# A change to a kernel

A Trainium2 kernel in raw Bass. Each change is traced through the code before it is run; then its result is given, and at the end why.

## The inputs

From the reference program:

~~~python
kernel_name = 'mk_seq_preln_d2_jaxref_r4_a28b4e'
~~~

The reference program's inputs, by name, type and shape:

~~~text
L0_attn_x: float32 [8, 512, 256]
L0_attn_Wqkv: float32 [768, 256]
L0_attn_bqkv: float32 [768]
L0_attn_Wproj: float32 [256, 256]
L0_attn_bproj: float32 [256]
L0_ffn_gate_w: float32 [256, 8]
L0_ffn_w1: float32 [8, 256, 1024]
L0_ffn_b1: float32 [8, 1024]
L0_ffn_w2: float32 [8, 1024, 256]
L0_ffn_b2: float32 [8, 256]
L1_attn_W_Q: float32 [16, 256, 1]
L1_attn_W_K: float32 [16, 256, 1]
L1_attn_W_V: float32 [16, 256, 64]
L1_attn_W_O: float32 [256, 64, 16]
L1_attn_ln1_w: float32 [256]
L1_attn_ln1_b: float32 [256]
L1_attn_ln2_w: float32 [256]
L1_attn_ln2_b: float32 [256]
L1_attn_W1: float32 [256, 1024]
L1_attn_b1: float32 [1024]
L1_attn_W2: float32 [1024, 256]
L1_attn_b2: float32 [256]
L1_ffn_router_w: float32 [256, 64]
L1_ffn_router_b: float32 [64]
L1_ffn_w1: float32 [64, 256, 64]
L1_ffn_b1: float32 [64, 64]
L1_ffn_w2: float32 [64, 64, 256]
L1_ffn_b2: float32 [64, 256]
L1_ffn_sw1: float32 [2, 256, 512]
L1_ffn_sb1: float32 [2, 512]
L1_ffn_sw2: float32 [2, 512, 256]
L1_ffn_sb2: float32 [2, 256]
~~~

## The kernel

This version passes the check below. Parts that the changes do not touch are left out, as marked.

~~~python
from contextlib import ExitStack
import numpy as np
import concourse.bass as bass
from concourse import mybir
F32 = mybir.dt.float32
F32R = mybir.dt.float32r
BF16 = mybir.dt.bfloat16
I32 = mybir.dt.int32
U32 = mybir.dt.uint32
ALU = mybir.AluOpType
ACT = mybir.ActivationFunctionType
AX = mybir.AxisListType
P = 128
B, S, D = 8, 512, 256
TOKENS = B * S
NT = TOKENS // P
TB = S // P
KC = D // P
# ... lines 19 to 23 left out
class Signal:
    def __init__(self, ctx, nc, name, per_turn=0, base=0):
        self.sem = ctx.enter_context(nc.semaphore(name))
        self.name, self.per_turn, self.base, self.n = name, per_turn, base, 0
    def tick(self, amount=1):
        self.n += amount
        return amount
    def at(self, count, turn=None):
        return (0 if turn is None else turn * self.per_turn) + (self.base + count)
# ... lines 33 to 40 left out
def rsqrt_refine(pool, step, turn, guess, half, tmp, three_halves):
    for _ in range(3):
# ... lines 43 to 46 left out
        pool.tensor_tensor(tmp, three_halves, tmp, ALU.subtract).then_inc(step.sem, step.tick())
# ... lines 48 to 50 left out
def attention0_phase(nc, g, t):
    W3 = 3 * D
    with ExitStack() as ctx:
        def sb(name, shape, dt=F32):
            return ctx.enter_context(nc.sbuf_tensor("a0_" + name, shape, dt))
        def ps(name, shape=(P, 512), dt=F32):
            return ctx.enter_context(nc.psum_tensor("a0_" + name, list(shape), dt))
        def sig(name, per_turn=0):
            return Signal(ctx, nc, "a0_" + name, per_turn)
# ... lines 60 to 75 left out
        turned = sb("turned", [P, 2, H0, DH0])
# ... lines 77 to 126 left out
        loaded, w_split = sig("loaded"), sig("w_split")
# ... lines 128 to 146 left out
        g.spent = range(loaded.sem.num, proj_added.sem.num + 1)
# ... lines 148 to 156 left out
        def stack_tile(engine, n, m, turned, straight, step, done, turn):
# ... lines 158 to 172 left out
            engine.tensor_tensor(qk[:, n], straight[:, :], turned[:, :], ALU.add).then_inc(step.sem, step.tick())
            engine.wait_ge(step.sem, step.at(step.n, turn))
            engine.tensor_tensor(q_stack[m][:, n, :, 2 * DH0:3 * DH0], qk[:, n, 0], q_stack[m][:, n, :, 0:DH0],
                                 ALU.subtract).then_inc(done.sem, done.tick())
            engine.tensor_tensor(k_stack[m][:, n, :, DH0:2 * DH0], qk[:, n, 1], k_stack[m][:, n, :, 0:DH0],
                                 ALU.subtract).then_inc(done.sem, done.tick())
# ... lines 179 to 182 left out
        def _(sp):
# ... lines 184 to 192 left out
            ):
                sp.dma_start(dst, src).then_inc(loaded.sem, loaded.tick(16))
# ... lines 195 to 202 left out
            for j in range(2):
                rows = slice(j * HALF, (j + 1) * HALF)
                for u in range(2):
                    cut = slice(u * HALF, (u + 1) * HALF)
                    sp.dma_start(const_raw[rows, 0, u, :], t["ident"][cut, :]).then_inc(const_loaded.sem, const_loaded.tick(16))
# ... lines 208 to 260 left out
        def _(dve):
# ... lines 262 to 289 left out
            dve.wait_ge(loaded.sem, loaded.at(3 * 16))
# ... lines 291 to 293 left out
            dve.tensor_tensor(w_lo[:, :, :], w_raw, w_hi[:, :, :], ALU.subtract).then_inc(w_split.sem, w_split.tick())
            def constants():
                dve.tensor_tensor(wp_lo[:, :, :], wp_raw, wp_hi[:, :, :], ALU.subtract).then_inc(w_split.sem, w_split.tick())
                assert w_split.n == SPLITS
                dve.tensor_copy(ident_r[:, :], g.ident[:, :]).then_inc(const_split.sem, const_split.tick())
# ... lines 299 to 305 left out
            def norm(s):
                for n in range(TB):
                    dve.tensor_scalar(xn[:, n, :], g.x[:, s * TB + n, :], mv[:, bass.ds(s * TB + n, 1), 0],
                                      rstd[:, bass.ds(s * TB + n, 1)],
                                      ALU.subtract, ALU.mult).then_inc(xn_ready.sem, xn_ready.tick())
            def low_parts(s, k):
                for c in range(KC):
                    dve.wait_ge(xT_hi.sem, xT_hi.at(c + 1, s))
                    dve.tensor_tensor(xnT_lo[:, c, :], ring[k][:, c * S:(c + 1) * S], xnT_hi[:, c, :],
                                      ALU.subtract).then_inc(xT_lo.sem, xT_lo.tick())
# ... lines 316 to 339 left out
            def low_att(s, k):
                for c in range(KC):
                    dve.wait_ge(attT_hi.sem, attT_hi.at(c + 1, s))
                    dve.tensor_tensor(xnT_lo[:, c, :], ring[k][:, c * S:(c + 1) * S], xnT_hi[:, c, :],
                                      ALU.subtract).then_inc(attT_lo.sem, attT_lo.tick())
# ... lines 345 to 350 left out
            def body(s, m, before, more):
# ... lines 352 to 355 left out
                for what, r in ORDER:
# ... lines 357 to 378 left out
                    if what == "a2":
# ... lines 380 to 384 left out
                        dve.scalar_tensor_tensor(out=at[:, :, :, 1], in0=top[r % 2][:, :, :], scalar=-1.0,
                                                 in1=at[:, :, :,
                                                        0], op0=ALU.mult, op1=ALU.subtract).then_inc(max_ready.sem, max_ready.tick())
# ... lines 388 to 406 left out
        def _(act):
            def high_parts(s, k):
                for c in range(KC):
                    act.wait_ge(xT_done.sem, xT_done.at(c + 1, s))
                    act.activation(xnT_hi[:, c, :], ring[k][:, c * S:(c + 1) * S], ACT.Copy).then_inc(xT_hi.sem, xT_hi.tick())
            def high_att(s, k):
                for c in range(KC):
                    act.wait_ge(attT_done.sem, attT_done.at(c + 1, s))
                    act.activation(xnT_hi[:, c, :], ring[k][:, c * S:(c + 1) * S], ACT.Copy).then_inc(attT_hi.sem, attT_hi.tick())
            def body(s, m, before, more):
                for what, r in ORDER:
                    k = PLACE.get((what, r), 0) % 3
                    if what == "x" and more:
                        high_parts(s + 1, k)
                    if what == "t" and before:
                        high_att(s - 1, k)
                    if what == "qk":
                        a, b = k_at(r), q_at(r)
                        act.wait_ge(transposed.sem, transposed.at(r + 1, s))
                        act.activation(kq_T[:, a:b + 1:b - a, :], banks(k), ACT.Copy).then_inc(evac.sem, evac.tick())
                    if what == "m":
                        act.wait_ge(max_turned.sem, max_turned.at(r + 1, s))
                        act.activation(qT_max[r % 2][:, :], pT[:, :], ACT.Copy).then_inc(max_evac.sem, max_evac.tick())
# ... lines 430 to 434 left out
                    if what == "h":
# ... lines 436 to 441 left out
                        act.activation(heads_T[:, :], pO[:, :], ACT.Copy).then_inc(heads_out.sem, heads_out.tick())
            turns(act, lambda: high_parts(0, 0), body, lambda: high_att(B - 1, 0))
        @block.tensor
        def _(pe):
            def split_product(out, pairs):
                ops = [(l[a], r_[b]) for l, r_ in pairs for a, b in ((0, 0), (0, 1), (1, 0))]
                for m, (l, r_) in enumerate(ops):
                    last = pe.matmul(out, l, r_, start=(m == 0), stop=(m == len(ops) - 1))
                return last
            def transpose_tokens(s, k):
                pe.wait_ge(xn_ready.sem, xn_ready.at(TB, s))
                for c in range(KC):
                    for n in range(TB):
                        last = pe.transpose(ring[k][:, c * S + n * P:c * S + (n + 1) * P], xn[:, n, c * P:(c + 1) * P],
                                            g.ident[:, :])
# ... lines 457 to 465 left out
            def transpose_att(s, k):
                pe.wait_ge(heads_taken.sem, heads_taken.at(PAIRS // 2, s))
                for c in range(KC):
                    for n in range(TB):
                        src = att[:, n, :, :].rearrange("p h d -> p (h d)")[:, c * P:(c + 1) * P]
                        last = pe.transpose(ring[k][:, c * S + n * P:c * S + (n + 1) * P], src, g.ident[:, :])
# ... lines 472 to 478 left out
            def prepare():
                pe.wait_ge(loaded.sem, loaded.at(3 * 16))
# ... lines 481 to 510 left out
            def body(s, m, before, more):
                pe.wait_ge(stacked.sem, stacked.at(2 * TB, s))
                absent = (() if before else ("t", "y")) + (() if more else ("x", "p"))
                for what, r in ORDER:
# ... lines 515 to 596 left out
                    elif what == "o":
                        pe.wait_ge(heads_out.sem, heads_out.at(r // 2 + 1, s))
                        for n in range(TB):
                            last = pe.transpose(pT[:, n * P:(n + 1) * P], heads_T[:, n * P:(n + 1) * P], g.ident[:, :])
# ... lines 601 to 606 left out
E0, F0 = 8, 1024
FC0 = F0 // P
SLOT_TOKENS = 256
ST = SLOT_TOKENS // P
SLOTS = (TOKENS * 2 + E0 * (SLOT_TOKENS - 1)) // SLOT_TOKENS
MAPPED = SLOTS + 1
REGION = TOKENS // SLOT_TOKENS
BLOCKS = E0 * REGION + SLOTS + 1 - 2 * REGION
HUGE = 1.0e38
def route0_phase(nc, g, t):
    with ExitStack() as ctx:
        def sb(name, shape, dt=F32):
            return ctx.enter_context(nc.sbuf_tensor("r0_" + name, shape, dt))
        def sig(name):
# ... lines 621 to 634 stand in the diff
        best = [sb(f"best{k}", [P, NT]) for k in range(2)]
        first, apart = sb("first", [P, GT]), sb("apart", [P, NT])
        both = sb("both", [P, GT, E0], BF16)
        rank = sb("rank", [P, GT, E0])
        head, region = sb("head", [P, E0]), sb("region", [P, E0])
        count, slots, slots_i = sb("count", [P, E0]), sb("slots", [P, E0]), sb("slots_i", [P, E0], I32)
        upto, one8 = sb("upto", [P, E0]), sb("one8", [P, E0])
        row_f = sb("row_f", [P, GT])
# ... lines 643 to 656 stand in the diff
        mapped, first_w1, first_w2, first_split = sig("mapped"), sig("first_w1"), sig("first_w2"), sig("first_split")
        block = ctx.enter_context(nc.Block())
# ... lines 659 to 665 stand in the diff
            ):
                sp.dma_start(dst, src).then_inc(loaded.sem, loaded.tick(16))
            sp.wait_ge(mapped.sem, mapped.at(1))
            e = sp.value_load(g.slot_expert[0:1, 0:1], min_val=0, max_val=E0 - 1)
            sp.dma_start(g.w1[:, :, :], t["w1_0"][bass.ds(e, 1)].rearrange("o (c p) f -> p (o c) f",
                                                                           p=P)).then_inc(first_w1.sem, first_w1.tick(16))
            sp.dma_start(g.w2[:, :, :], t["w2_0"][bass.ds(e, 1)].rearrange("o (c p) d -> p (o c) d",
# ... lines 673 to 696 left out
        def _(dve):
# ... lines 698 to 707 left out
                dve.wait_ge(stat_step.sem, stat_step.at(stat_step.n))
                dve.tensor_scalar(var[:, cut], mv[:, cut, 1], EPS, None, ALU.add).then_inc(stat_step.sem, stat_step.tick())
                dve.wait_ge(stat_step.sem, stat_step.at(stat_step.n))
                dve.tensor_scalar(half[:, cut], var[:, cut], 0.5, None, ALU.mult).then_inc(seeded.sem, seeded.tick())
                rsqrt_seed(dve, seeded, None, rstd[:, cut], var[:, cut])
            def normalise(q):
                dve.wait_ge(refined.sem, refined.at(12 * (q + 1)))
# ... lines 715 to 726 stand in the diff
                cut = slice(q * GT, (q + 1) * GT)
                dve.wait_ge(logits_done.sem, logits_done.at(q + 1))
                dve.tensor_copy(logits[:, :, :], lg_ps[:, 0:GT * E0].rearrange("p (n e) -> p n e",
                                                                              n=GT)).then_inc(logits_taken.sem, logits_taken.tick())
                dve.wait_ge(logits_taken.sem, logits_taken.at(q + 1))
                current = logits
                for k in range(2):
# ... lines 734 to 739 left out
                    dve.scalar_tensor_tensor(out=C[:, :, :], in0=ids, scalar=float(-E0), in1=A[:, :, :],
# ... lines 741 to 744 left out
                    dve.tensor_scalar(first[:, :], first[:, :], float(E0), None, ALU.add).then_inc(route_step.sem,
# ... lines 746 to 759 left out
            def place(q):
                cut = slice(q * GT, (q + 1) * GT)
                dve.wait_ge(ranked.sem, ranked.at(q + 1))
                dve.tensor_tensor(rank[:, :, :], rank_ps[:, 0:GT * E0].rearrange("p (n e) -> p n e", n=GT),
                                  head[:, :].unsqueeze(1).broadcast_to([P, GT, E0]), ALU.add).then_inc(route_step.sem,
# ... lines 765 to 771 left out
                    routed()
                    dve.tensor_copy(g.row[k][:, cut], row_f[:, :]).then_inc(rows_ready.sem, rows_ready.tick())
                    dve.wait_ge(rows_ready.sem, rows_ready.at(rows_ready.n))
                dve.tensor_tensor(head[:, :], head[:, :], count_ps, ALU.add).then_inc(rank_taken.sem, rank_taken.tick())
                dve.wait_ge(rank_taken.sem, rank_taken.at(q + 1))
            dve.memset(three_halves[:, :], 1.5)
            dve.memset(ones[:, :], 1.0).then_inc(split.sem, split.tick())
# ... lines 779 to 795 stand in the diff
                choose(q)
# ... lines 797 to 804 stand in the diff
            dve.tensor_tensor(count[:, :], head[:, :], region[:, :], ALU.subtract).then_inc(route_step.sem, route_step.tick())
            routed()
            dve.tensor_scalar(slots_i[:, :], count[:, :], float(SLOT_TOKENS - 1), None, ALU.add).then_inc(route_step.sem,
                    route_step.tick())
            routed()
            dve.tensor_scalar(slots_i[:, :], slots_i[:, :], SLOT_TOKENS.bit_length() - 1, None,
                              ALU.logical_shift_right).then_inc(route_step.sem, route_step.tick())
# ... lines 812 to 817 left out
            dve.tensor_tensor(passed[:, :, :], slot_ids[:, :, :], upto[0:1, :].unsqueeze(1).broadcast_to([1, MAPPED, E0]),
# ... lines 819 to 821 left out
            dve.tensor_tensor(passed_slots[:, :, :], passed[:, :, :], slots[0:1, :].unsqueeze(1).broadcast_to([1, MAPPED, E0]),
# ... lines 823 to 826 left out
            dve.tensor_tensor(gone[:, :], slot_ids[:, :, 0], gone[:, :], ALU.subtract).then_inc(route_step.sem, route_step.tick())
# ... lines 828 to 830 left out
            dve.tensor_scalar(over[:, :], over[:, :], float(E0 - 1), None, ALU.min).then_inc(route_step.sem, route_step.tick())
# ... lines 832 to 842 left out
            routed()
            dve.wait_ge(first_w1.sem, first_w1.at(16))
            dve.tensor_copy(g.w1_first[0][:, :, :], g.w1[:, :, :]).then_inc(first_split.sem, first_split.tick())
            dve.wait_ge(first_split.sem, first_split.at(1))
            dve.tensor_tensor(g.w1_first[1][:, :, :], g.w1[:, :, :], g.w1_first[0][:, :, :],
                              ALU.subtract).then_inc(first_split.sem, first_split.tick())
# ... lines 849 to 869 stand in the diff
            act.activation(g.w2_first[:, :, :], g.w2[:, :, :], ACT.Copy)
        @block.tensor
        def _(pe):
            def turn(q):
# ... lines 874 to 903 stand in the diff
                if q:
                    pe.wait_ge(rank_taken.sem, rank_taken.at(q))
                pe.matmul(rank_ps[:, 0:GT * E0], tri[:, :], both[:, :, :].rearrange("p n e -> p (n e)"), start=True, stop=False)
                for n in range(GT - 1):
                    pe.matmul(rank_ps[:, (n + 1) * E0:GT * E0].rearrange("p (n e) -> p n e", e=E0), ones[:, :],
                              both[:, n:n + 1, :].broadcast_to([P, GT - 1 - n, E0]), start=False, stop=(n == GT - 2))
                for n in range(GT):
                    last = pe.matmul(count_ps, ones[:, :], both[:, n, :], start=(n == 0), stop=(n == GT - 1))
                last.then_inc(ranked.sem, ranked.tick())
            pe.wait_ge(split.sem, split.at(7))
# ... lines 914 to 920 stand in the diff
                if q + 1 < GROUPS:
                    find_logits(q + 1)
def experts0_phase(nc, g, t):
    with ExitStack() as ctx:
        def sb(name, shape, dt=F32):
            return ctx.enter_context(nc.sbuf_tensor("e0_" + name, shape, dt))
        def sig(name, per_turn=0, base=0):
            return Signal(ctx, nc, "e0_" + name, per_turn, base)
        w1, w2 = g.w1, g.w2
        w1_parts = [g.w1_first, [sb(f"w1_{part}1", [P, KC, F0], F32R) for part in ("hi", "lo")]]
        w2_parts = [[g.w2_first, sb("w2_lo0", [P, FC0, D], F32R)], [sb(f"w2_{part}1", [P, FC0, D], F32R) for part in ("hi", "lo")]]
        b1, b2 = [sb(f"b1_{k}", [P, FC0]) for k in range(2)], [sb(f"b2_{k}", [P, D]) for k in range(2)]
        xs = [sb(f"xs{k}", [P, ST, D]) for k in range(2)]
        xT_hi, xT_lo = (sb(f"xT_{part}", [P, KC, SLOT_TOKENS], F32R) for part in ("hi", "lo"))
        h = sb("h", [P, FC0, SLOT_TOKENS])
        h_parts = [sb(f"h_{part}", [P, FC0, SLOT_TOKENS], F32R) for part in ("hi", "lo")]
        ys = [sb(f"ys{k}", [P, ST, D]) for k in range(2)]
        x_ps = ctx.enter_context(nc.psum_tensor("e0_x_ps", [P, KC * SLOT_TOKENS], F32))
        h_ps = ctx.enter_context(nc.psum_tensor("e0_h_ps", [P, FC0 * SLOT_TOKENS], F32))
        y_ps = [ctx.enter_context(nc.psum_tensor(f"e0_y_ps{n}", [P, 512], F32)) for n in range(ST)]
# ... lines 941 to 952 left out
        y_done, y_ready = sig("y_done", 2, 1), sig("y_ready", 2 * ST, ST)
        stored = [sig(f"stored{k}", 16, 16) for k in range(2)]
        block = ctx.enter_context(nc.Block())
        rows_in = t["sorted_x"].rearrange("(s n p) d -> s p n d", p=P, n=ST)
        rows_out = t["sorted_y"].rearrange("(s n p) d -> s p n d", p=P, n=ST)
        def load(sp, slot, kn, free, weights=True):
            e = sp.value_load(g.slot_expert[0:1, bass.ds(slot, 1)], min_val=0, max_val=E0 - 1)
# ... lines 960 to 973 left out
        def transpose_x(pe, kn):
            for c in range(KC):
                for n in range(ST):
                    at = c * SLOT_TOKENS + n * P
                    last = pe.transpose(x_ps[:, at:at + P], xs[kn][:, n, c * P:(c + 1) * P], g.ident[:, :])
# ... lines 979 to 981 left out
        def _(sp):
            load(sp, 0, 0, lambda what: None, weights=False)
            with sp.Fori(0, TURNS) as i:
                for k in range(2):
                    def free(what):
# ... lines 987 to 993 left out
                        else:
                            sp.wait_ge(y_ready.sem, y_ready.at(k * ST, i))
                    load(sp, i * 2 + (k + 1), 1 - k, free)
        @block.gpsimd
        def _(pool):
# ... lines 999 to 1001 left out
            def store_slot(k, i, slot):
                at = pool.value_load(g.slot_block[0:1, bass.ds(slot, 1)], min_val=0, max_val=BLOCKS - 1)
                pool.wait_ge(y_ready.sem, y_ready.at((k + 1) * ST, i))
# ... lines 1005 to 1013 left out
        def _(dve):
            for k, sem in enumerate((h_hi, h_lo, y_ready, h_ready, h_done, y_done)):
# ... lines 1016 to 1021 left out
            dve.tensor_tensor(flat(xT_lo[:, :, :]), x_ps[:, :], flat(xT_hi[:, :, :]), ALU.subtract).then_inc(x_lo.sem, 1)
            def slot(k, i, more):
                hi, lo = w1_parts[1 - k]
                def hidden(b):
                    cut = slice(PER_BANK * b, PER_BANK * (b + 1))
                    dve.wait_ge(h_hi.sem, h_hi.at(k * BANKS + b + 1, i))
                    dve.tensor_tensor(h_parts[1][:, cut, :], h[:, cut, :], h_parts[0][:, cut, :],
                                      ALU.subtract).then_inc(h_lo.sem, h_lo.tick())
                def low_half(f):
                    dve.tensor_tensor(lo[:, :, f], w1[:, :, f], hi[:, :, f], ALU.subtract).then_inc(w1_split.sem, w1_split.tick())
                dve.wait_ge(w2_hi.sem, w2_hi.at(k, i))
                dve.tensor_tensor(w2_parts[k][1][:, :, :], w2[:, :, :], w2_parts[k][0][:, :, :],
                                  ALU.subtract).then_inc(w2_lo.sem, w2_lo.tick())
                hidden(0)
                hidden(1)
                if more:
                    dve.wait_ge(w1_loaded.sem, w1_loaded.at(16 * (k + 1), i))
                    dve.wait_ge(h_done.sem, h_done.at(k * BANKS, i))
                    dve.tensor_copy(hi[:, :, :], w1[:, :, :]).then_inc(w1_split.sem, w1_split.tick())
# ... lines 1041 to 1043 left out
                if more:
                    dve.wait_ge(x_hi.sem, x_hi.at(k + 1, i))
                    dve.tensor_tensor(flat(xT_lo[:, :, :]), x_ps[:, :], flat(xT_hi[:, :, :]),
                                      ALU.subtract).then_inc(x_lo.sem, x_lo.tick())
# ... lines 1048 to 1052 left out
                for n in range(ST):
                    dve.tensor_tensor(ys[k][:, n, :], y_ps[n][:, 0:D], b2[k][:, :], ALU.add).then_inc(y_ready.sem,
                            y_ready.tick())
            with dve.Fori(0, TURNS) as i:
                for k in range(2):
                    slot(k, i, True)
                for sem in (h_lo, w1_split, w2_lo, x_lo, y_ready):
                    sem.close()
            for sem in (h_lo, w2_lo, y_ready):
# ... lines 1062 to 1064 left out
        def _(act):
            act.wait_ge(x_transposed.sem, x_transposed.at(0))
            act.activation(flat(xT_hi[:, :, :]), x_ps[:, :], ACT.Copy).then_inc(x_hi.sem, 1)
            def slot(k, i, more):
                act.wait_ge(rest_loaded[k].sem, rest_loaded[k].at(32 * k, i))
                def high(b):
                    cut = slice(PER_BANK * b, PER_BANK * (b + 1))
                    act.wait_ge(h_ready.sem, h_ready.at(k * FC0 + PER_BANK * (b + 1), i))
                    act.activation(h_parts[0][:, cut, :], h[:, cut, :], ACT.Copy).then_inc(h_hi.sem, h_hi.tick())
# ... lines 1074 to 1085 left out
                if more:
                    act.wait_ge(x_transposed.sem, x_transposed.at(k + 1, i))
                    act.wait_ge(h_done.sem, h_done.at((k + 1) * BANKS, i))
                    act.activation(flat(xT_hi[:, :, :]), x_ps[:, :], ACT.Copy).then_inc(x_hi.sem, x_hi.tick())
                    act.wait_ge(w2_loaded.sem, w2_loaded.at(16 * (k + 1), i))
                    act.wait_ge(y_done.sem, y_done.at(k, i))
                    act.activation(w2_parts[1 - k][0][:, :, :], w2[:, :, :], ACT.Copy).then_inc(w2_hi.sem, w2_hi.tick())
# ... lines 1093 to 1099 left out
        def _(pe):
            pe.wait_ge(x_loaded.sem, x_loaded.at(0))
            transpose_x(pe, 0)
            def slot(k, i, more):
                pe.wait_ge(x_lo.sem, x_lo.at(k, i))
                for b in range(BANKS):
# ... lines 1106 to 1109 left out
                    for f in range(PER_BANK * b, PER_BANK * (b + 1)):
                        ops = [(w1_parts[k][a][:, c, f * P:(f + 1) * P], (xT_hi, xT_lo)[m][:, c, :])
                               for c in range(KC) for a, m in ((0, 0), (0, 1), (1, 0))]
                        at = f * SLOT_TOKENS
                        for m, (l, r) in enumerate(ops):
                            last = pe.matmul(h_ps[:, at:at + SLOT_TOKENS], l, r, start=(m == 0), stop=(m == len(ops) - 1))
# ... lines 1116 to 1121 left out
                pe.wait_ge(y_ready.sem, y_ready.at(k * ST, i))
                for b in range(BANKS):
                    pe.wait_ge(h_lo.sem, h_lo.at(k * BANKS + b + 1, i))
                    for f in range(PER_BANK * b, PER_BANK * (b + 1)):
                        for n in range(ST):
                            for m, (a, w) in enumerate(((0, 0), (0, 1), (1, 0))):
# ... lines 1128 to 1139 left out
HC = HD1 // P
# ... lines 1141 to 1143 left out
def attention1_phase(nc, g, t):
    with ExitStack() as ctx:
        def sb(name, shape, dt=F32):
            return ctx.enter_context(nc.sbuf_tensor("a1_" + name, shape, dt))
        def ps(name):
            return ctx.enter_context(nc.psum_tensor("a1_" + name, [P, S], F32))
        def sig(name, per_turn=0, base=0):
            return Signal(ctx, nc, "a1_" + name, per_turn, base)
        QUAD = 32
        ROWS = QUAD + H1
        parts = lambda name, shape: [sb(f"{name}_{part}", shape, F32R) for part in ("hi", "lo")]
# ... lines 1155 to 1174 left out
        yT = sb("yT", [P, KC, S])
# ... lines 1176 to 1193 left out
        loaded, piece_hi, split = sig("loaded"), sig("piece_hi"), sig("split")
# ... lines 1195 to 1206 left out
        weighted_ready, scanned, turned = sig("weighted_ready", 2 * HC), sig("scanned", 2 * HC), sig("turned", 2 * HC)
# ... lines 1208 to 1230 left out
        def _(sp):
# ... lines 1232 to 1236 left out
            ):
                sp.dma_start(dst, src).then_inc(loaded.sem, loaded.tick(16))
# ... lines 1239 to 1259 left out
            def store_tokens(s):
                sp.wait_ge(added.sem, added.at(TB, s))
                sp.dma_start(t["x3"][s:s + 1, :, :, :].rearrange("o p n d -> p (o n) d"),
                             g.x[:, s * TB:(s + 1) * TB, :]).then_inc(loaded.sem, loaded.tick(16))
# ... lines 1264 to 1268 left out
            for n in range(STAGES):
# ... lines 1270 to 1275 left out
                for at in (() if c == 5 else (n - 1, n) if c == 6 else (n,)):
                    if at + QUERIES < CHUNKS:
                        sp.wait_ge(turned.sem, turned.at(2 * (at + 1)))
# ... lines 1279 to 1281 left out
            sp.wait_ge(loaded.sem, loaded.at(loaded.n))
        @block.gpsimd
        def _(pool):
# ... lines 1285 to 1319 left out
            for n in range(STAGES):
                s, c, done, u = n // HC, n % HC, n - 1, n - BACK
                if 0 <= done < CHUNKS:
                    pool.wait_ge(turned.sem, turned.at(2 * (done + 1)))
# ... lines 1324 to 1327 left out
                if 0 <= u < CHUNKS:
                    pool.wait_ge(hid_hi.sem, hid_hi.at(u + 1))
                    pool.tensor_tensor(hidden_parts[:, u % 2, 1, :], hidden[u % 2][:, :], hidden_parts[:, u % 2, 0, :],
                                       ALU.subtract).then_inc(hid_lo.sem, hid_lo.tick())
                if 0 <= done < CHUNKS:
                    pool.wait_ge(heads_hi.sem, heads_hi.at(done + 1))
                    pool.tensor_tensor(head_parts[:, done % 2, 1, :], heads[done % 2][:, :], head_parts[:, done % 2, 0, :],
                                       ALU.subtract).then_inc(heads_lo.sem, heads_lo.tick())
# ... lines 1336 to 1346 left out
        def _(dve):
# ... lines 1348 to 1358 left out
            dve.wait_ge(loaded.sem, loaded.at(8 * 16))
# ... lines 1360 to 1362 left out
            for k in range(2):
                dve.tensor_tensor(b2_rows[QUAD:QUAD + 1, k, :], b2_raw[:, :], b2_rows[0:1, 0, :],
                                  ALU.subtract).then_inc(stat_step.sem)
            dve.wait_ge(stat_step.sem, SET_UP)
            def low_weights(m):
                _, _, c, n = BIG[m]
                dve.wait_ge(piece_hi.sem, piece_hi.at(m + 1))
                dve.tensor_tensor(part_of(m, 1), raw(m, c, n), part_of(m, 0), ALU.subtract).then_inc(split.sem, split.tick())
# ... lines 1371 to 1404 left out
            def front(s, m, at):
                if at in ("low0", "low1"):
                    c = int(at[3])
                    dve.wait_ge(yF_hi.sem, yF_hi.at(c + 1, s))
                    dve.tensor_tensor(front_T[m][1][:, c, :], yT[:, c, :], front_T[m][0][:, c, :],
                                      ALU.subtract).then_inc(yF_lo.sem, yF_lo.tick())
# ... lines 1411 to 1421 left out
            def back(s, at):
# ... lines 1423 to 1445 left out
                if at == "low":
                    for c in range(KC):
                        dve.wait_ge(yB_hi.sem, yB_hi.at(c + 1, s))
                        dve.tensor_tensor(back_T[1][:, c, :], yT[:, c, :], back_T[0][:, c, :],
                                          ALU.subtract).then_inc(yB_lo.sem, yB_lo.tick())
# ... lines 1451 to 1466 left out
            def weigh_queries(n, j):
# ... lines 1468 to 1473 left out
                dve.tensor_tensor(weighted[:, k, j, :], row[:, :], queries[n % QUERIES][:, j, :],
                                  ALU.mult).then_inc(turned.sem, turned.tick())
# ... lines 1476 to 1496 left out
            for n in range(STAGES):
                s, c, m = n // HC, n % HC, (n // HC + 1) % 2
                if n < CHUNKS:
                    dve.wait_ge(v_done.sem, v_done.at(n + 1))
                    dve.wait_ge(keys_landed[n % KEYS].sem, keys_landed[n % KEYS].at(32 * (n // KEYS + 1)))
                    if n:
                        dve.wait_ge(turned.sem, turned.at(2 * n - 1))
# ... lines 1504 to 1541 left out
        def _(act):
            def high_weights(m):
                _, _, c, n = BIG[m]
                act.wait_ge(staged[STAGED[m][0]].sem, STAGED[m][1])
                act.activation(part_of(m, 0), raw(m, c, n), ACT.Copy).then_inc(piece_hi.sem, piece_hi.tick())
# ... lines 1547 to 1559 left out
            def channels(s, c, ps_, done, full, high, dst, scale, shift):
# ... lines 1561 to 1564 left out
                act.activation(dst[0][:, c, :], yT[:, c, :], ACT.Copy).then_inc(high.sem, high.tick())
# ... lines 1566 to 1581 left out
            def hidden_chunk(u):
# ... lines 1583 to 1590 left out
                act.activation(hidden_parts[:, u % 2, 0, :], hidden[u % 2][:, :], ACT.Copy).then_inc(hid_hi.sem, hid_hi.tick())
            high_weights(0)
            norm_front(0)
            act.wait_ge(loaded.sem, loaded.at(8 * 16))
# ... lines 1595 to 1602 left out
            for n in range(STAGES):
# ... lines 1604 to 1606 left out
                if 0 <= done < CHUNKS:
                    act.wait_ge(heads_ready.sem, heads_ready.at(done + 1))
                    if done == 0:
                        act.wait_ge(split.sem, split.at(3))
                    if done >= 2:
                        act.wait_ge(wo_done.sem, wo_done.at(done - 1))
                    act.activation(head_parts[:, done % 2, 0, :], heads[done % 2][:, :], ACT.Copy).then_inc(heads_hi.sem,
# ... lines 1614 to 1632 left out
        def _(pe):
            pe.wait_ge(loaded.sem, loaded.at(8 * 16))
            TERMS = ((0, 0), (0, 1), (1, 0))
            def product(out, pairs):
                ops = [(l[a], r[b]) for l, r in pairs for a, b in TERMS]
# ... lines 1638 to 1652 left out
            def value(n):
                s, c = n // HC, n % HC
                if n == 0:
                    pe.wait_ge(split.sem, split.at(2))
                if n >= 2:
                    pe.wait_ge(turned.sem, turned.at(2 * (n - 1)))
# ... lines 1659 to 1669 left out
            def find_angles(s, q):
                pe.wait_ge(yF_lo.sem, yF_lo.at(KC, s))
                if s == 0:
                    pe.wait_ge(split.sem, split.at(1))
# ... lines 1674 to 1682 left out
            def up(u):
                if u == 0:
                    pe.wait_ge(split.sem, split.at(4))
# ... lines 1686 to 1692 left out
            def down(u):
                if u == 0:
                    pe.wait_ge(split.sem, split.at(5))
# ... lines 1696 to 1699 left out
            def weigh(n):
                if n == 0:
                    pe.wait_ge(split.sem, split.at(3))
# ... lines 1703 to 1776 left out
def experts1_phase(nc, g, t, out):
    with ExitStack() as ctx:
        def sb(name, shape, dt=F32):
            return ctx.enter_context(nc.sbuf_tensor("e1_" + name, shape, dt))
        def ps(name):
            return ctx.enter_context(nc.psum_tensor("e1_" + name, [P, 512], F32))
        def sig(name, per_turn=0, base=0):
            return Signal(ctx, nc, "e1_" + name, per_turn, base)
        parts = lambda name, shape: [sb(f"{name}_{part}", shape, F32R) for part in ("hi", "lo")]
# ... lines 1786 to 1807 left out
        yT = parts("yT", [P, KC, S])
# ... lines 1809 to 1817 left out
        turned, yT_ready, y_hi, y_lo = sig("turned"), sig("yT_ready"), sig("y_hi"), sig("y_lo")
        logits_done, shares_done, exp_step = sig("logits_done"), sig("shares_done"), sig("exp_step")
# ... lines 1820 to 1842 left out
        def _(sp):
# ... lines 1844 to 1875 left out
            for i in range(B):
                if i + 1 < B:
                    sp.wait_ge(turned.sem, turned.at(KC * (i + 1)))
# ... lines 1879 to 1909 left out
        def _(dve):
            dve.memset(kept_one[:, :, E1:BIASES], 1.0)
            def split_piece(m):
# ... lines 1913 to 1917 left out
                dve.tensor_tensor(piece[1], STAGES[m % 2], piece[0], ALU.subtract).then_inc(w_ready.sem, w_ready.tick())
# ... lines 1919 to 1940 left out
            def take_logits(i):
                if i == 0:
                    dve.wait_ge(small.sem, small.at(5 * 16))
                dve.wait_ge(logits_done.sem, logits_done.at(i + 1))
# ... lines 1945 to 1951 left out
            def exponents():
                settled()
                dve.tensor_tensor(expd[:, :, :], logits[:, :, :], top8[:, :, 0:1].broadcast_to([P, TB, E1]),
                                  ALU.subtract).then_inc(exp_step.sem, 1)
# ... lines 1956 to 1972 left out
            def low_tokens(i):
                for k in range(KC):
                    dve.wait_ge(y_hi.sem, y_hi.at(KC * i + k + 1))
                    dve.tensor_tensor(yT[1][:, k, :], yT_next[:, k, :], yT[0][:, k, :], ALU.subtract).then_inc(y_lo.sem,
# ... lines 1977 to 1990 left out
            for i in range(B):
                for q in range(CH):
# ... lines 1993 to 2001 left out
                    dve.tensor_tensor(h_parts[q % 2][1][:, :], h[:, q % 2, :], h_parts[q % 2][0][:, :],
                                      ALU.subtract).then_inc(h_lo.sem, h_lo.tick())
# ... lines 2004 to 2037 left out
        def _(act):
            def turn(i, k):
                act.wait_ge(turned.sem, turned.at(KC * i + k + 1))
                act.activation(yT_next[:, k, :], pro_ps[:, :], ACT.Copy).then_inc(yT_ready.sem, yT_ready.tick())
            def high_tokens(i):
                if i:
                    act.wait_ge(up_done.sem, up_done.at(CH * i))
                act.wait_ge(yT_ready.sem, yT_ready.at(KC * (i + 1)))
                for k in range(KC):
                    act.activation(yT[0][:, k, :], yT_next[:, k, :], ACT.Copy).then_inc(y_hi.sem, y_hi.tick())
# ... lines 2048 to 2050 left out
            def shares_by_expert(i):
                act.wait_ge(shares_done.sem, shares_done.at(i + 1))
                act.activation(share_rows, pro_ps[0:BIASES, :], ACT.Copy).then_inc(shares_out.sem, shares_out.tick())
# ... lines 2054 to 2091 left out
        def _(pe):
            TERMS = ((0, 0), (0, 1), (1, 0))
# ... lines 2094 to 2115 left out
            def up(i, q):
# ... lines 2117 to 2123 left out
                for cols in (slice(0, S // 2), slice(S // 2, S)):
                    ops = [(w1[a][:, k, c * P:(c + 1) * P], yT[b][:, k, cols]) for k in range(KC) for a, b in TERMS]
# ... lines 2126 to 2168 left out
def build(nc, t, out):
    with ExitStack() as ctx:
        g = Globals()
        g.ident = ctx.enter_context(nc.sbuf_tensor("ident_f32", [P, P], F32))
# ... lines 2173 to 2177 left out
        with ExitStack() as room:
# ... lines 2179 to 2185 left out
            with ExitStack() as weights:
                g.w1 = weights.enter_context(nc.sbuf_tensor("e0_w1", [P, KC, F0], F32))
                g.w2 = weights.enter_context(nc.sbuf_tensor("e0_w2", [P, FC0, D], F32))
                g.w1_first = [weights.enter_context(nc.sbuf_tensor(f"e0_w1_{part}0", [P, KC, F0], F32R)) for part in ("hi", "lo")]
# ... lines 2190 to 2260 left out
~~~

## The check

Each version is built for the chip and then run in the instruction-level simulator with its race detector on. The run must end, and the outputs must be finite and agree with the reference within bounds. A version can fail by a data race, a semaphore race, a deadlock, NaN or inf, wrong values, a read of memory that it has not written, or a refusal by the build. The simulator fills memory that was never written with NaN and refuses most reads of bytes that still belong to an earlier tile.

## Change 1, to the kernel above

~~~diff
--- before.py
+++ after.py
@@ -621,14 +621,12 @@
             return Signal(ctx, nc, "r0_" + name)
         GROUPS, GT = B // 2, 2 * TB
         tiles_of = lambda q: range(q * GT, (q + 1) * GT)
-        gate_raw = sb("gate_raw", [P, KC, E0])
-        gate_hi, gate_lo = sb("gate_hi", [P, KC, E0], F32R), sb("gate_lo", [P, KC, E0], F32R)
+        gate = sb("gate", [P, KC, E0])
         tri_raw, tri, ones = sb("tri_raw", [P, P]), sb("tri", [P, P], BF16), sb("ones", [P, P], BF16)
         expert_ids, slot_ids = sb("expert_ids", [P, NT, E0]), sb("slot_ids", [1, MAPPED, E0])
         stats, mv = sb("stats", [P, NT, 6]), sb("mv", [P, NT, 2])
         var, rstd, newton, half, three_halves = (sb(n_, [P, NT]) for n_ in ("var", "rstd", "newton", "half", "three_halves"))
-        yT_hi, yT_lo = ([sb(f"yT_{part}{q}", [P, KC, S], F32R) for q in range(2)] for part in ("hi", "lo"))
-        lgT = [sb(f"lgT{j}", [E0, S]) for j in range(2)]
+        yT = [sb(f"yT{j}", [P, KC, S]) for j in range(2)]
         logits, masked = sb("logits", [P, GT, E0]), sb("masked", [P, GT, E0])
         A, C = sb("A", [P, GT, E0]), sb("C", [P, GT, E0])
         pick = [sb(f"pick{k}", [P, GT, E0]) for k in range(2)]
@@ -643,14 +641,12 @@
         passed, passed_slots = sb("passed", [1, MAPPED, E0]), sb("passed_slots", [1, MAPPED, E0])
         over, gone = sb("over", [1, MAPPED]), sb("gone", [1, MAPPED])
         yT_ps = [ctx.enter_context(nc.psum_tensor(f"r0_yT_ps{q}", [P, KC * S], F32)) for q in range(2)]
-        lgT_ps = [ctx.enter_context(nc.psum_tensor(f"r0_lgT_ps{q}", [P, 512], F32)) for q in range(2)]
         lg_ps = ctx.enter_context(nc.psum_tensor("r0_lg_ps", [P, 512], F32))
         rank_ps = ctx.enter_context(nc.psum_tensor("r0_rank_ps", [P, 512], F32))
         count_ps = rank_ps[:, GT * E0:(GT + 1) * E0]
         loaded, split = sig("loaded"), sig("split")
         stat_step, seeded, refined = sig("stat_step"), sig("seeded"), sig("refined")
-        y_ready, turned, hi_ready, lo_ready = sig("y_ready"), sig("turned"), sig("hi_ready"), sig("lo_ready")
-        by_expert, experts_out = sig("by_expert"), sig("experts_out")
+        y_ready, turned, yT_ready = sig("y_ready"), sig("turned"), sig("yT_ready")
         logits_done, logits_taken = sig("logits_done"), sig("logits_taken")
         route_step, picked, ranked, rank_taken = sig("route_step"), sig("picked"), sig("ranked"), sig("rank_taken")
         rows_ready, exp_step, written = sig("rows_ready"), sig("exp_step"), sig("written")
@@ -659,7 +655,7 @@
         @block.sync
         def _(sp):
             for dst, src in (
-                (gate_raw[:, :, :], t["gate0"].rearrange("(c p) e -> p c e", p=P)),
+                (gate[:, :, :], t["gate0"].rearrange("(c p) e -> p c e", p=P)),
                 (tri_raw[:, :], t["earlier"][:, :]),
                 (expert_ids[:, :, :], t["expert_ids"].partition_broadcast(P)),
                 (slot_ids[:, :, :], t["slot_ids"].rearrange("(o s) e -> o s e", o=1)),
@@ -715,12 +711,6 @@
                 for n in tiles_of(q):
                     dve.tensor_scalar(g.y[:, n, :], g.x[:, n, :], mv[:, n, 0:1], rstd[:, n:n + 1],
                                       ALU.subtract, ALU.mult).then_inc(y_ready.sem, y_ready.tick())
-            def low_parts(q):
-                for j in range(2):
-                    for c in range(KC):
-                        dve.wait_ge(hi_ready.sem, hi_ready.at((2 * q + j) * KC + c + 1))
-                        dve.tensor_tensor(yT_lo[j][:, c, :], yT_ps[j][:, c * S:(c + 1) * S], yT_hi[j][:, c, :],
-                                          ALU.subtract).then_inc(lo_ready.sem, lo_ready.tick())
             wide = lambda ap: ap.unsqueeze(2).broadcast_to([P, GT, E0])
             ids = expert_ids[:, 0:GT, :]
             def choose(q):
@@ -779,17 +769,13 @@
             dve.memset(one8[:, :], 1.0).then_inc(split.sem, split.tick())
             statistics(0)
             dve.wait_ge(loaded.sem, loaded.at(4 * 16))
-            dve.tensor_copy(gate_hi[:, :, :], gate_raw[:, :, :]).then_inc(split.sem, split.tick())
             dve.tensor_copy(tri[:, :], tri_raw[:, :]).then_inc(split.sem, split.tick())
             dve.tensor_scalar(region[:, :], expert_ids[:, 0, :], float(TOKENS), None, ALU.mult).then_inc(split.sem, split.tick())
             dve.wait_ge(split.sem, split.at(split.n))
-            dve.tensor_tensor(gate_lo[:, :, :], gate_raw[:, :, :], gate_hi[:, :, :], ALU.subtract).then_inc(split.sem,
-                    split.tick())
             dve.tensor_copy(head[:, :], region[:, :]).then_inc(split.sem, split.tick())
             dve.wait_ge(split.sem, split.at(split.n))
             normalise(0)
             statistics(1)
-            low_parts(0)
             normalise(1)
             statistics(2)
             for q in range(GROUPS):
@@ -797,8 +783,6 @@
                 if q == 0:
                     statistics(3)
                 place(q)
-                if q + 1 < GROUPS:
-                    low_parts(q + 1)
                 if q + 2 < GROUPS:
                     normalise(q + 2)
             dve.tensor_tensor(apart[:, :], best[1][:, :], best[0][:, :], ALU.subtract).then_inc(exp_step.sem, exp_step.tick())
@@ -849,21 +833,14 @@
             dve.wait_ge(first_split.sem, first_split.at(2))
         @block.scalar
         def _(act):
-            def high_parts(q):
+            for q in range(GROUPS):
                 if q:
-                    act.wait_ge(by_expert.sem, by_expert.at(2 * q))
+                    act.wait_ge(logits_done.sem, logits_done.at(q))
                 for j in range(2):
                     for c in range(KC):
                         act.wait_ge(turned.sem, turned.at((2 * q + j) * KC + c + 1))
-                        act.activation(yT_hi[j][:, c, :], yT_ps[j][:, c * S:(c + 1) * S], ACT.Copy).then_inc(hi_ready.sem,
-                                hi_ready.tick())
-            for q in range(GROUPS):
-                high_parts(q)
-                for j in range(2):
-                    act.wait_ge(by_expert.sem, by_expert.at(2 * q + j + 1))
-                    if q:
-                        act.wait_ge(logits_done.sem, logits_done.at(q))
-                    act.activation(lgT[j][:, :], lgT_ps[j][0:E0, :], ACT.Copy).then_inc(experts_out.sem, experts_out.tick())
+                        act.activation(yT[j][:, c, :], yT_ps[j][:, c * S:(c + 1) * S], ACT.Copy).then_inc(yT_ready.sem,
+                                yT_ready.tick())
             act.wait_ge(exp_step.sem, exp_step.at(1))
             act.activation(g.share[1][:, :], apart[:, :], ACT.Exp).then_inc(exp_step.sem, exp_step.tick())
             act.wait_ge(first_w2.sem, first_w2.at(16))
@@ -874,30 +851,24 @@
                 for j in range(2):
                     pe.wait_ge(y_ready.sem, y_ready.at(q * GT + (j + 1) * TB))
                     if q:
-                        pe.wait_ge(lo_ready.sem, lo_ready.at((2 * (q - 1) + j + 1) * KC))
+                        pe.wait_ge(yT_ready.sem, yT_ready.at((2 * (q - 1) + j + 1) * KC))
                     for c in range(KC):
                         for n in range(TB):
                             last = pe.transpose(yT_ps[j][:, c * S + n * P:c * S + (n + 1) * P],
                                                 g.y[:, q * GT + j * TB + n, c * P:(c + 1) * P], g.ident[:, :])
                         last.then_inc(turned.sem, turned.tick())
             def find_logits(q):
-                for j in range(2):
-                    pe.wait_ge(lo_ready.sem, lo_ready.at((2 * q + j + 1) * KC))
-                    if q:
-                        pe.wait_ge(experts_out.sem, experts_out.at(2 * (q - 1) + j + 1))
-                    ops = [(b_[:, c, :], a[:, c, :]) for c in range(KC)
-                           for a, b_ in ((yT_hi[j], gate_hi), (yT_hi[j], gate_lo), (yT_lo[j], gate_hi))]
-                    for m, (l, r_) in enumerate(ops):
-                        last = pe.matmul(lgT_ps[j][0:E0, :], l, r_, start=(m == 0), stop=(m == len(ops) - 1))
-                    last.then_inc(by_expert.sem, by_expert.tick())
-            def by_tokens(q):
-                if q:
+                if q == 0:
+                    pe.wait_ge(loaded.sem, loaded.at(4 * 16))
+                else:
                     pe.wait_ge(logits_taken.sem, logits_taken.at(q))
                 for j in range(2):
-                    pe.wait_ge(experts_out.sem, experts_out.at(2 * q + j + 1))
+                    pe.wait_ge(yT_ready.sem, yT_ready.at((2 * q + j + 1) * KC))
                     for n in range(TB):
-                        last = pe.matmul(lg_ps[:, (j * TB + n) * E0:(j * TB + n + 1) * E0], lgT[j][:, n * P:(n + 1) * P],
-                                         g.ident[0:E0, 0:E0], start=True, stop=True)
+                        at = (j * TB + n) * E0
+                        for c in range(KC):
+                            last = pe.matmul(lg_ps[:, at:at + E0], yT[j][:, c, n * P:(n + 1) * P], gate[:, c, :],
+                                             start=(c == 0), stop=(c == KC - 1))
                 last.then_inc(logits_done.sem, logits_done.tick())
             def find_ranks(q):
                 pe.wait_ge(picked.sem, picked.at(q + 1))
@@ -914,7 +885,6 @@
             turn(0)
             find_logits(0)
             for q in range(GROUPS):
-                by_tokens(q)
                 if q + 1 < GROUPS:
                     turn(q + 1)
                 find_ranks(q)
~~~

### Trace

**Step 1. Hunks in order.**
- Hunk 1: `gate_raw`, `gate_hi`, `gate_lo` become one F32 `gate`. The four F32R buffers `yT_hi`/`yT_lo` and the two `lgT` become `yT[0..1]`, F32 `[P, KC, S]`.
- Hunk 2: the `lgT_ps` banks go. `hi_ready`, `lo_ready`, `by_expert` and `experts_out` go, and `yT_ready` arrives.
- Hunk 3: the first load's destination is `gate`.
- Hunk 4: DVE's `low_parts` is removed.
- Hunk 5: the `gate_hi` copy and the `gate_lo` subtract go, each with its `split` tick. The `low_parts(0)` call goes.
- Hunk 6: the `low_parts(q + 1)` call goes.
- Hunk 7: ACT now copies `yT_ps` to `yT` and no longer evacuates `lgT`.
- Hunk 8: PE `turn` waits `yT_ready`. `find_logits` writes `lg_ps` directly. `by_tokens` goes.
- Hunk 9: the `by_tokens(q)` call goes.

**Step 2. Space and names.** The four split buffers took 4 x 2 x 512 x 4 = 16384 bytes per partition, and the new pair takes 8192. `lgT` and two gate buffers also leave, and two PSUM banks are freed. Nothing grows. Within the printed lines of the phase, no use of `gate_raw`, `lgT` or `lo_ready` survives.

**Step 3. Who writes `gate` before PE reads it?** The sync queue loads it as the first of four DMAs, each `then_inc(loaded.sem, loaded.tick(16))`. PE's `find_logits(0)` has `pe.wait_ge(loaded.sem, loaded.at(4 * 16))`. The full 64 means all four landed, since each DMA contributes at most 16. DVE waits for the same 64. That read is ordered.

**Step 4. `yT` and `yT_ps` across turns.** KC = 2, so each turn ticks `turned` 4 times and `yT_ready` 4 times.
- q=0: ACT waits `turned` at 1, 2, 3, 4 and copies; `yT_ready` reaches 4.
- q=1: PE `turn(1)` waits `yT_ready.at(2)` for j=0 and `at(4)` for j=1 before overwriting `yT_ps[j]`. ACT is the only remaining reader of `yT_ps`, so this covers it.
- ACT at q=1 first waits `logits_done.at(1)`, which rides on the last matmul of `find_logits(0)`. The Trainium skill's TensorE page says matmuls complete in program order, so every read of `yT` by that call is over.
- Last, q=3: PE waits `yT_ready` at 10 and 12; ACT waits `logits_done.at(3)`. The counts line up.

**Step 5. `lg_ps` reuse and accumulation.** `find_logits(q)` for q >= 1 waits `logits_taken.at(q)`, and DVE ticks that on its copy out of `lg_ps` in `choose(q-1)`. For n=0, j=0 the pair is `start=(c == 0)` then `stop` at c=1, into columns 0..7; the next pair uses 8..15, and the last uses 56..63. Does a later `start` in the same bank damage an earlier group? It clears bits but not data, and each earlier pair is already closed. The values stay.

Operands: stationary `yT[j][:, c, n*P:(n+1)*P]` is [128, 128] F32, moving `gate[:, c, :]` is [128, 8] F32, and the output is [128, 8] fp32 in one bank. Both inputs are in SBUF with the same dtype. The product is tokens by experts, the layout that `choose` reads. No rounding to F32R is needed for plain F32 operands.

**Step 6. Order of calls on PE.** The sequence becomes `turn(0)`, `find_logits(0)`, then for q: `turn(q+1)`, `find_ranks(q)`, `find_logits(q+1)`. `find_ranks(0)` needs `picked` 1, which needs `choose(0)`, which needs `logits_done` 1. That comes from the earlier `find_logits(0)`. No cycle is formed by these waits alone.

**Step 7. Counts on `split`, whose ticks were removed.** Before the change, the printed DVE ticks are:
- `memset(ones)`: 1
- `memset(one8)`: 2
- `gate_hi`: 3
- `tri`: 4
- `region`: 5
- `gate_lo`: 6
- `head`: 7

Seven in all. After the change:
- `ones`: 1
- `one8`: 2
- `tri`: 3
- `region`: 4
- `head`: 5

The two DVE waits `split.at(split.n)` take the trace-time count, so they adapt to 4 and 5. Does every consumer adapt?

The tensor block holds `pe.wait_ge(split.sem, split.at(7))`, just after `last.then_inc(ranked.sem, ranked.tick())` and before `turn(0)`. Hunk 8 ends at `pe.wait_ge(picked.sem, picked.at(q + 1))`, and hunk 9 begins at `turn(0)`, old line 914. The wait is old line 913, outside both hunks, so it keeps the literal 7. `Signal.at` returns `base + count` = 0 + 7.

**Step 8. Could another increment supply 6 and 7?** The old literal 7 equals exactly the seven printed DVE ticks, and it guarded `head`'s tick along with the rest. If a left-out engine block ticked `split` as well, 7 would not have covered the last DVE tick. Old lines 673-696 and 832-842 are not printed. The latter run on DVE only after all `choose` and `place` calls, too late to help. The printed phase lines give 5 as the value reached before PE's wait.

**Step 9. Following the stall.** PE stops at its first instruction of the phase with `split` at 5 against 7. `turn(0)` never issues, so `turned` stays 0 and ACT stops at `turned.at(1)`. DVE runs `normalise(0)`, `statistics(1)`, `normalise(1)` and `statistics(2)`, then stops in `choose(0)` at `logits_done.at(1)`. The later DVE code cannot be reached, `mapped` is not reached by the printed route, and sync stops at `mapped.at(1)`. All parties wait on PE, and PE waits on ticks that no longer exist.

**Step 10. Other removed waits, briefly.** PE's matmuls with `tri` and `ones` in `find_ranks` come after the same `split` wait; nothing reaches them here. ACT's former wait on `by_expert` guarded buffers that no longer exist. Full F32 products only raise precision, so no value fault shows.

**Step 11. Weighing.** The new data path (`yT`, `gate`, `lg_ps`) is ordered and legal. The one fault is the stale literal in `split.at(7)` against five remaining ticks. It holds on every schedule and comes before any output of the routing phase. The forecast is a hang at PE's wait; the only doubt is an unseen tick in a left-out block, which the old exact count of seven argues against.

Verdict before the run: it deadlocks (chance of passing: 3 in 100).

### Result

The version deadlocked.

~~~text
DeadlockException: Deadlock detected!
simulate(): machine quiescent with 21 timeline(s) still parked — deadlock:
  core 0 I-5802: parked on SemWait { wait: SyncWait { sync_type: semaphore, id: 159, ant_name: Some("r0_mapped"), wait_mode: sem_ge_imm, wait_value: Some(1), wait_reg: None }, receive_overhead_ns: 0 }
  core 0 I-5895: parked on SemWait { wait: SyncWait { sync_type: semaphore, id: 156, ant_name: Some("r0_rows_ready"), wait_mode: sem_ge_imm, wait_value: Some(1), wait_reg: None }, receive_overhead_ns: 8 }
  core 0 I-6227: parked on SemWait { wait: SyncWait { sync_type: semaphore, id: 150, ant_name: Some("r0_logits_done"), wait_mode: sem_ge_imm, wait_value: Some(1), wait_reg: None }, receive_overhead_ns: 7 }
[cut]
~~~

## Trying a fix

Steps 7 to 9 found this: the tensor block still waits for `split` at 7, while five printed ticks remain. The cut message shows the consequences, `r0_logits_done` and `r0_mapped` each awaited at 1. The repair makes that literal 5, which still covers `tri`, `ones` and `head`.

~~~diff
--- before.py
+++ after.py
@@ -882,5 +882,5 @@
                     last = pe.matmul(count_ps, ones[:, :], both[:, n, :], start=(n == 0), stop=(n == GT - 1))
                 last.then_inc(ranked.sem, ranked.tick())
-            pe.wait_ge(split.sem, split.at(7))
+            pe.wait_ge(split.sem, split.at(5))
             turn(0)
             find_logits(0)
~~~

DVE reaches five ticks before `normalise(0)`, so PE passes its wait and `turn(0)` starts the chain. The fifth tick follows DVE's wait for four, so `tri` and `ones` are complete. The new data path then runs for the first time: plain F32 matmuls into `lg_ps`, and the reuse of `yT`. The waits on `logits_taken`, `yT_ready` and `logits_done` appear to cover these. A left-out consumer of `split` or of a removed name is the remaining risk. Chance of passing: 88 in 100.

The patched version passed the check.

The pass confirms that five increments of `split` arrive and that the new path through `yT`, `gate` and `lg_ps` gives values within bounds in the simulator; the patched version was not run on a chip. The patch cures the fault and gives up no overlap and no part of the change. `split.at(split.n)` in PE's block, traced after DVE's, would likely serve as well.

## Why change 1 failed

The rule, from the code, is that a wait above the total of all increments never passes. Before the change, DVE's seven ticks met PE's literal exactly, the last of them from the copy into `head`, so `ones` and `tri` were written before PE read them. A chip would be harmed too (not run): the hang-debugging page of the Trainium skill lists unsatisfiable semaphore waits as a cause of hangs.

The trace in hindsight. The forecast was right. Step 7 decided it by recounting the ticks against the unchanged literal, and step 9 followed the stall to `logits_done.at(1)` and `mapped.at(1)`, both of which the message prints. PE's own stop at `split.at(7)` and ACT's at `turned.at(1)` are not in the printed part; the pass after a patch that alters only that literal ties the deadlock to PE's wait. Step 8 left a doubt about ticks in left-out lines; the deadlock shows that no such tick made up the missing two, and the patched version's pass shows that 5 is reached. The pass also supports steps 3 to 5 on the new F32 path in the simulator.

To carry over. When a change removes instructions that tick a semaphore, recount the remaining ticks and compare them with every wait on it in any engine's block, above all waits written as a literal that the diff does not touch.
